# Attention stack with cross attention, six local layers and top-2 expert routing

A Trainium2 kernel in raw Bass, and a series of changes to it. Each change is traced through the code, then its result is given.

The kernel keeps 16 sequences of 128 × 128 activations in `x_all` and runs them through attention stages, six feed-forward layers with local attention, a causal and a cross-attention stage, and a mixture of eight experts. The attention stages take the sequences in pairs, one per lane `j`, and the expert stage takes four groups of four tiles. PE does products and transposes into the PSUM tensor `P`, VectorE and ScalarE evacuate it into `bufA`, `bufB`, `bufC` and smaller buffers, and GpSimd computes powers and part of the rotary products. The sync queue loads inputs, constants and weights. Each engine runs its own instruction stream, and only counting semaphores, whose expected values inside the loops are computed from the loop indices, order one engine against another.

## The inputs

The reference program's inputs, by name, type and shape:

~~~text
x: float32 [16, 128, 128]
ctx_1024: float32 [16, 128, 128]
L0_attn_Wq: float32 [128, 128]
L0_attn_bq: float32 [128]
L0_attn_Wk: float32 [128, 128]
L0_attn_bk: float32 [128]
L0_attn_Wv: float32 [128, 128]
L0_attn_bv: float32 [128]
L0_attn_temperature: float32 [16, 1, 1]
L0_xattn_W_qa: float32 [8, 128, 128]
L0_xattn_b_qa: float32 [8, 128]
L0_xattn_W_ka: float32 [8, 128, 128]
L0_xattn_b_ka: float32 [8, 128]
L0_xattn_W_va: float32 [8, 128, 128]
L0_xattn_b_va: float32 [8, 128]
L0_xattn_W_qt: float32 [8, 128, 128]
L0_xattn_b_qt: float32 [8, 128]
L0_xattn_W_kt: float32 [8, 128, 128]
L0_xattn_b_kt: float32 [8, 128]
L0_xattn_W_vt: float32 [8, 128, 128]
L0_xattn_b_vt: float32 [8, 128]
L0_xattn_W_o: float32 [8, 128, 128]
L0_xattn_b_o: float32 [8, 128]
L0_xattn_W_ffn: float32 [8, 128, 128]
L0_xattn_b_ffn: float32 [8, 128]
L0_xattn_gamma: float32 [8, 128]
L0_xattn_beta: float32 [8, 128]
L0_xattn_gating_factor: float32 [8]
L0_ffn_Wqkv: float32 [6, 128, 3072]
L0_ffn_q_scale: float32 [6, 64]
L0_ffn_k_scale: float32 [6, 64]
L0_ffn_Wo: float32 [6, 1024, 128]
L0_ffn_ln_g: float32 [6, 128]
L0_ffn_ln_b: float32 [6, 128]
L0_ffn_W1: float32 [6, 128, 682]
L0_ffn_b1: float32 [6, 682]
L0_ffn_W2: float32 [6, 341, 128]
L0_ffn_b2: float32 [6, 128]
L1_attn_w_qkv: float32 [128, 384]
L1_attn_b_qkv: float32 [384]
L1_attn_w_dense: float32 [128, 128]
L1_attn_b_dense: float32 [128]
L1_xattn_Wq: float32 [128, 128]
L1_xattn_Wk: float32 [128, 128]
L1_xattn_Wv: float32 [128, 128]
L1_ffn_gate_w: float32 [128, 8]
L1_ffn_gate_b: float32 [8]
L1_ffn_sh_w1: float32 [128, 512]
L1_ffn_sh_b1: float32 [512]
L1_ffn_sh_w2: float32 [512, 128]
L1_ffn_sh_b2: float32 [128]
L1_ffn_ew1: float32 [8, 128, 512]
L1_ffn_eb1: float32 [8, 512]
L1_ffn_ew2: float32 [8, 512, 128]
L1_ffn_eb2: float32 [8, 128]
~~~

## The kernel

This version passes the check below. Parts that the changes do not touch are left out, as marked.

~~~python
import numpy as np
import concourse.bass as bass
from concourse import mybir
from contextlib import ExitStack
from types import SimpleNamespace
fp32 = mybir.dt.float32
bf16 = mybir.dt.bfloat16
u32 = mybir.dt.uint32
ALU = mybir.AluOpType
ACT = mybir.ActivationFunctionType
AX = mybir.AxisListType
BATCH, T, D = 16, 128, 128
LANES = range(2)
PAIRS = BATCH // 2
EXPERT = 3
DEPTH, LH, LD = 6, 16, 64
INNER = LH * LD
HALF = int(D * 4 * 2 / 3)
HCH = [(c, min(128, HALF - c)) for c in range(0, HALF, 128)]
NE, EI = 8, 512
EPS = 1e-5
TILES = 4
GROUPS = BATCH // TILES
def program(nc, t, out):
    ctx = ExitStack()
    with ctx:
        def sb(name, shape, dt=fp32):
            return ctx.enter_context(nc.sbuf_tensor(name, shape, dt))
        def sem(name):
            return ctx.enter_context(nc.semaphore(name))
        def sems(prefix, names):
            return SimpleNamespace(**{n: sem(f"{prefix}_{n}") for n in names.split()})
        x_all = sb("x_all", [T, BATCH, D])
        x_base = sb("x_base", [T, BATCH, D])
        ctx_all = sb("ctx_all", [T, BATCH, D])
        ident = sb("ident", [128, 128])
        ident_bf = sb("ident_bf", [128, 128], bf16)
        shift = sb("shift", [128, 128])
        local_mask = sb("local_mask", [128, 512], bf16)
        causal_mask = sb("causal_mask", [128, 512], bf16)
        ones_row = sb("ones_row", [1, 128])
        const_eps = sb("const_eps", [128, 1])
        const_mhalf = sb("const_mhalf", [128, 2 * LH])
        expert_no = sb("expert_no", [128, TILES, NE])
        a_wkv = sb("a_wkv", [D, 2 * D])
        a_wq = sb("a_wq", [D, D])
        a_bias = sb("a_bias", [1, 3 * D])
        head_mask = sb("head_mask", [128, 4])
        head_temp = sb("head_temp", [128, 1])
        mask_temp = sb("mask_temp", [128, 4])
# ... lines 51 to 104 left out
        nrmT = cl
        idx = bufC[:, 1, 1472:1504].bitcast(u32).rearrange("p (t e) -> p t e", e=NE)
        P = ctx.enter_context(nc.psum_tensor("P", [128, 2, 2048], fp32))
        load = sems("load", "a x c m consts out")
        wt = [sem("layer_weights_even"), sem("layer_weights_odd")]
        setup = sems("setup", "const wT_ps wT temp gate_exp gate_1e ratio fold vals_b pad_c")
        gate_seen = sem("gate_seen")
        norm = sems("norm", "stats mv veps rstd")
        core = sems("core", "scores nb probs probsT probsT_act probsT_dve av rz o oT oT_sb proj")
# ... lines 114 to 118 left out
        y = sems("crs", "xT xT_sb qkv qkv_sb qkT qkT_sb sum x_done")
        m = sems("moe", "x2 x_in xT xT_sb logits lg nmax sub ex z rz prob top idx idxf den den_eps rden share hot w wT wT_sb "
                        "h g y acc x_done")
        CORE_B, CORE_C = BATCH, BATCH + DEPTH * BATCH
        NORM_B = 3 * BATCH
        NORM_C = NORM_B + DEPTH * BATCH
        NORM_D = NORM_C + 3 * BATCH
        block = ctx.enter_context(nc.Block())
        BY_ROW_8 = [4 * b + r for r in range(4) for b in range(2)]
        BY_ROW_16 = [4 * b + r for r in range(4) for b in range(4)]
        BY_ROW_LOCAL = [2 * b + r for r in range(2) for b in range(LH // 2)]
        def slots(ap, n, w):
            return ap.rearrange("p (s w) -> p s w", w=w)[:, 0:n, :]
        def cols(ap, n):
            return ap.unsqueeze(2).broadcast_to([ap.shape[0], ap.shape[1], n])
        def one(buf, n):
            return buf[:, bass.ds(n, 1), :].rearrange("p a d -> p (a d)")
        LAYER_DMAS = 8 + 3 * len(HCH)
        N_CONSTS, N_A, N_X, N_C, N_M = 11, 9, 22, 4, 8 + 2 * NE
        @block.sync
        def _(sp):
            for name, dst in [("ident", ident[:]), ("ident_bf", ident_bf[:]), ("head_mask", head_mask[:]),
                              ("x_cos", x_cos[:]), ("x_sin", x_sin[:]), ("shift", shift[:]),
                              ("local_mask", local_mask[:]), ("causal_mask", causal_mask[:]),
                              ("f_cos", f_cosb[:]), ("f_sin", f_sinb[:]), ("expert_no", expert_no[:])]:
                sp.dma_start(dst, t[name]).then_inc(load.consts, 16)
            sp.dma_start(x_all[:], t["x"].rearrange("b t d -> t b d")).then_inc(load.a, 16)
            sp.dma_start(ctx_all[:], t["ctx_1024"].rearrange("b t d -> t b d")).then_inc(load.a, 16)
            for k, wn in enumerate(["Wk", "Wv"]):
                sp.dma_start(a_wkv[:, k * D:(k + 1) * D], t["L0_attn_" + wn]).then_inc(load.a, 16)
            sp.dma_start(a_wq[:], t["L0_attn_Wq"]).then_inc(load.a, 16)
            for k, bn in enumerate(["bk", "bv", "bq"]):
                sp.dma_start(a_bias[:, k * D:(k + 1) * D], t["L0_attn_" + bn].unsqueeze(0)).then_inc(load.a, 16)
            temp = t["L0_attn_temperature"]
            sp.dma_start(head_temp[:], bass.AP(temp.tensor, 0, [[1, 16], [0, 8], [1, 1]])).then_inc(load.a, 16)
            for k, wn in enumerate(["qa", "qt", "ka", "kt", "va", "vt", "o", "ffn"]):
                sp.dma_start(xw_raw[:, k, :], t["L0_xattn_W_" + wn][EXPERT]).then_inc(load.x, 16)
                sp.dma_start(x_bias[:, k * D:(k + 1) * D], t["L0_xattn_b_" + wn][EXPERT:EXPERT + 1, :]).then_inc(load.x, 16)
            for k, wn in enumerate(["Wq", "Wk", "Wv"]):
                sp.dma_start(xw_raw[:, 8 + k, :], t["L1_xattn_" + wn]).then_inc(load.x, 16)
            sp.dma_start(gate_col[:], t["L0_xattn_gating_factor"][EXPERT:EXPERT + 1].partition_broadcast(128)).then_inc(load.x, 16)
            sp.dma_start(x_gamma[:], t["L0_xattn_gamma"][EXPERT].unsqueeze(1)).then_inc(load.x, 16)
            sp.dma_start(x_beta[:], t["L0_xattn_beta"][EXPERT].unsqueeze(1)).then_inc(load.x, 16)
            def layer(p, L):
                def pick(name):
                    ap = t["L0_ffn_" + name]
                    if isinstance(L, int):
                        return ap[L]
                    ap = ap[bass.ds(L, 1)]
                    return ap.rearrange("a b c -> (a b) c") if len(ap.shape) == 3 else ap.rearrange("a b -> (a b)")
                w2, b1 = pick("W2"), pick("b1")
                moves = [(f_wqkv[:, p, :], pick("Wqkv")),
# ... lines 171 to 177 left out
                for k, (lo, w) in enumerate(HCH):
                    moves.append((f_w2[0:w, p, k, :], w2[lo:lo + w, :]))
                    for s in range(2):
                        moves.append((f_b1[0:w, p, s, k:k + 1], b1[s * HALF + lo:s * HALF + lo + w].unsqueeze(1)))
                for dst, src in moves:
                    sp.dma_start(dst, src).then_inc(wt[p], 16)
                assert len(moves) == LAYER_DMAS
            layer(0, 0)
# ... lines 186 to 211 left out
        def _(pe):
            def project(dst, lhsT, rhs, bias_row, stop=True):
                pe.matmul(dst, ones_row[:], bias_row, start=True, stop=False, skip_group_check=True)
                return pe.matmul(dst, lhsT, rhs, start=False, stop=stop, skip_group_check=True)
            def transposes(j, src, n, at=0):
                for k in range(n):
                    ins = pe.transpose(P[:, j, (at + k) * 128:(at + k + 1) * 128],
                                       src[:, k * 128:(k + 1) * 128], ident[:])
                return ins
            def attend(cnt, n_blocks, order, per_head, width, slot, o_cols, vcol):
# ... lines 222 to 236 left out
                for j in LANES:
                    pe.wait_ge(core.o, cnt(j))
                    transposes(j, o_cols(j), len(order) * width // 128).then_inc(core.oT, 1)
            pe.wait_ge(load.consts, 16 * N_CONSTS)
            pe.wait_ge(load.x, 16 * N_X)
            for k in range(11):
                ins = pe.transpose(P[:, 0, k * 128:(k + 1) * 128], xw_raw[:, k, :], ident[:])
            ins.then_inc(setup.wT_ps, 1)
            pe.wait_ge(setup.const, 1)
            pe.wait_ge(load.a, 16 * N_A)
            pe.wait_ge(setup.wT, 1)
            with pe.Fori(0, PAIRS) as i:
                def cnt(j):
                    return 2 * i + j + 1
                def norm_cnt(k, j):
                    return 6 * i + 2 * k + j + 1
                for j in LANES:
                    pe.wait_ge(a.x_in, cnt(j))
                    pe.transpose(P[:, j, 0:128], xl[:, j, :], ident[:])
                    pe.transpose(P[:, j, 128:256], cl[:, j, :], ident[:]).then_inc(a.xT, 1)
                for j in LANES:
                    pe.wait_ge(a.xT_sb, cnt(j))
# ... lines 259 to 278 left out
                for j in LANES:
                    pe.wait_ge(a.oT_sb, cnt(j))
                    pe.transpose(P[:, j, 0:128], bufC[:, j, 0:128], ident[:]).then_inc(a.attn, 1)
                for j in LANES:
                    pe.wait_ge(a.x1, cnt(j))
                    pe.transpose(P[:, j, 0:128], xl[:, j, :], ident[:]).then_inc(x.xT, 1)
                for j in LANES:
                    pe.wait_ge(x.xT_sb, cnt(j))
# ... lines 287 to 311 left out
                for j in LANES:
                    pe.wait_ge(x.yn, cnt(j))
                    pe.transpose(P[:, j, 0:128], nrm[:, j, :], ident[:]).then_inc(x.ynT, 1)
                for j in LANES:
                    pe.wait_ge(x.ynT_sb, cnt(j))
                    project(P[:, j, 0:128], nrmT[:, j, :], xwT[:, 7, :], x_bias[:, 896:1024]).then_inc(x.ffn, 1)
            with pe.Fori(0, DEPTH // 2) as d2:
                for p in range(2):
                    pe.wait_ge(wt[p], 16 * LAYER_DMAS * (d2 + 1))
                    pe.sem_inc(gate_seen, 1)
                    with pe.Fori(0, PAIRS) as i:
                        def cnt(j):
                            return (2 * d2 + p) * BATCH + 2 * i + j + 1
                        def core_cnt(j):
                            return CORE_B + cnt(j)
                        for j in LANES:
                            pe.wait_ge(f.x_in, cnt(j))
                            pe.transpose(P[:, j, 0:128], xl[:, j, :], ident[:]).then_inc(f.xT, 1)
                        for j in LANES:
                            pe.wait_ge(f.xT_sb, cnt(j))
# ... lines 332 to 341 left out
                        def rotated(j, lo):
                            for k in range(8):
                                at = lo + k * 128
                                pe.matmul(P[:, j, at:at + 128], bufA[:, j, at:at + 128], ident[:],
                                          is_transpose=True, start=True, stop=False)
                                ins = pe.matmul(P[:, j, at:at + 128], bufC[:, j, at:at + 128], ident[:],
                                                is_transpose=True, start=False, stop=True)
                            return ins
# ... lines 350 to 376 left out
                        for j in LANES:
                            pe.wait_ge(f.xn, cnt(j))
                            pe.transpose(P[:, j, 0:128], nrm[:, j, :], ident[:]).then_inc(f.xnT, 1)
                        for j in LANES:
                            pe.wait_ge(f.xnT_sb, cnt(j))
# ... lines 382 to 387 left out
                        for j in LANES:
# ... lines 389 to 393 left out
                            ins.then_inc(f.ffn, 1)
            pe.wait_ge(load.c, 16 * N_C)
            with pe.Fori(0, PAIRS) as i:
                def cnt(j):
                    return 2 * i + j + 1
                def cau_cnt(j):
                    return CORE_C + 4 * i + j + 1
                def crs_cnt(j):
                    return CORE_C + 4 * i + 2 + j + 1
                def norm_cnt(k, j):
                    return NORM_C + 6 * i + 2 * k + j + 1
                for j in LANES:
                    pe.wait_ge(c.x_in, cnt(j))
                    pe.transpose(P[:, j, 0:128], xl[:, j, :], ident[:])
                    pe.transpose(P[:, j, 128:256], cl[:, j, :], ident[:]).then_inc(c.xT, 1)
                for j in LANES:
                    pe.wait_ge(c.xT_sb, cnt(j))
# ... lines 411 to 430 left out
                for j in LANES:
                    pe.wait_ge(c.x1, cnt(j))
                    pe.transpose(P[:, j, 0:128], xl[:, j, :], ident[:]).then_inc(y.xT, 1)
                for j in LANES:
                    pe.wait_ge(y.xT_sb, cnt(j))
# ... lines 436 to 449 left out
                attend(crs_cnt, 8, BY_ROW_8, 1, 16, 32, None, lambda h, k: 256 + h * 17)
            pe.wait_ge(load.m, 16 * N_M)
            with pe.Fori(0, GROUPS) as g:
                pe.wait_ge(m.x_in, g + 1)
# ... lines 454 to 461 left out
                def inner(e):
                    for k in range(EI // 128):
                        turn = e * (EI // 128) + k
                        if turn >= 4:
                            pe.wait_ge(m.g, g * 36 + turn - 3)
                        pe.matmul(P[:, 0, k * 512:(k + 1) * 512], m_w1[:, e, k * 128:(k + 1) * 128], xT,
                                  start=True, stop=True).then_inc(m.h, 1)
                def outer(e):
                    pe.wait_ge(m.g, g * 36 + 4 * e + 4)
                    if e >= 4:
                        pe.wait_ge(m.acc, g * (NE + 1) + e - 3)
                    bank = P[:, 1, (e % 4) * 512:(e % 4 + 1) * 512]
                    src = (bufA, bufB)[e % 2]
                    for q in range(TILES):
# ... lines 476 to 479 left out
                        for k in range(EI // 128):
                            ins = pe.matmul(dst, src[:, 0, k * 512 + q * 128:k * 512 + (q + 1) * 128], m_w2[:, e, k, :],
                                            start=e < NE and k == 0, stop=k == EI // 128 - 1)
                    ins.then_inc(m.y, 1)
                inner(0)
                pe.wait_ge(m.w, g + 1)
                for k in range(TILES):
                    ins = pe.transpose(P[0:NE, 1, 1536 + k * 128:1536 + (k + 1) * 128], bufC[:, 1, 1024 + k * NE:1024 + (k + 1) * NE], ident[:])
                ins.then_inc(m.wT, 1)
                pe.wait_ge(m.wT_sb, g + 1)
# ... lines 490 to 494 left out
        def _(dve):
            def hold():
                dve.sem_inc(gate_seen, 1)
            def moments(cnt, src, k):
                dve.bn_stats(st[:, k, :], src).then_inc(norm.stats, 1)
                dve.wait_ge(norm.stats, cnt)
                hold()
                dve.bn_aggr(mv[:, k, :], st[:, k, :]).then_inc(norm.mv, 1)
            def normalise(cnt, dst, src, k):
                dve.wait_ge(norm.rstd, cnt)
                return dve.tensor_scalar(dst, src, mv[:, k, 0:1], rstd[:, k, :], ALU.subtract, ALU.mult)
            def row_max(s, cnt, heads, keys):
                for j in LANES:
                    dve.wait_ge(s.scores, cnt(j))
                    dve.tensor_reduce(bias[:, j, 0:heads], slots(P[:, j, :], heads, keys), AX.X, ALU.max,
                                      negate=True).then_inc(s.nb, 1)
            def probs_half(cnt, n):
                for j in LANES:
                    dve.wait_ge(core.probsT, cnt(j))
                    dve.tensor_copy(bufC[:, j, n:2 * n], P[:, j, n:2 * n]).then_inc(core.probsT_dve, 1)
            def heads_out(cnt, heads, width, slot, dst):
                for j in LANES:
                    dve.wait_ge(core.av, cnt(j))
                    o = slots(P[:, j, :], heads, slot)
                    dve.reciprocal(rz[:, j, 0:heads], o[:, :, width]).then_inc(core.rz, 1)
                    dve.wait_ge(core.rz, cnt(j))
                    dve.tensor_tensor(dst(j).rearrange("p (h w) -> p h w", w=width), o[:, :, 0:width],
                                      cols(rz[:, j, 0:heads], width), ALU.mult).then_inc(core.o, 1)
            dve.memset(ones_row[:], 1.0)
            dve.memset(const_eps[:], EPS)
            dve.memset(const_mhalf[:], -0.5)
            dve.memset(vals[:], 1.0)
            dve.memset(pad[:], 0.0).then_inc(setup.const, 1)
            dve.sem_inc(x.x_done, 2)
            dve.sem_inc(f.x_done, 2)
            dve.sem_inc(y.x_done, 2)
            dve.sem_inc(m.x_done, 1)
            dve.wait_ge(load.consts, 16 * N_CONSTS)
            dve.wait_ge(load.a, 16 * N_A)
            dve.tensor_scalar(mask_temp[:], head_mask[:], head_temp[:, 0:1], None, ALU.mult).then_inc(setup.temp, 1)
            dve.wait_ge(setup.gate_exp, 1)
            dve.tensor_scalar(gate_1e[:], gate_e[:], 1.0, None, ALU.add).then_inc(setup.gate_1e, 1)
            dve.wait_ge(setup.gate_1e, 1)
            dve.reciprocal(ratio[:], gate_1e[:]).then_inc(setup.ratio, 1)
            dve.wait_ge(setup.ratio, 1)
            dve.tensor_scalar(x_cos[:, D:2 * D], x_cos[:, D:2 * D], ratio[:, 0:1], None, ALU.mult)
            dve.tensor_scalar(x_sin[:, D:2 * D], x_sin[:, D:2 * D], ratio[:, 0:1], None, ALU.mult).then_inc(setup.fold, 1)
            dve.wait_ge(setup.fold, 1)
            dve.wait_ge(setup.wT_ps, 1)
            dve.tensor_copy(xwT[:].rearrange("p k d -> p (k d)"), P[:, 0, 0:11 * 128]).then_inc(setup.wT, 1)
            with dve.Fori(0, PAIRS) as i:
                def cnt(j):
                    return 2 * i + j + 1
                def norm_cnt(k, j):
                    return 6 * i + 2 * k + j + 1
                for j in LANES:
                    dve.wait_ge(x.x_done, cnt(j))
                    dve.tensor_scalar(xl[:, j, :], one(x_all, 2 * i + j), 1.0, None, ALU.mult)
                    dve.tensor_scalar(cl[:, j, :], one(ctx_all, 2 * i + j), 1.0, None, ALU.mult).then_inc(a.x_in, 1)
                for j in LANES:
                    dve.wait_ge(a.xT, cnt(j))
                    dve.tensor_copy(xcT[:, j, :], P[:, j, 0:256]).then_inc(a.xT_sb, 1)
                row_max(a, cnt, 16, 128)
                for j in LANES:
# ... lines 559 to 563 left out
                    dve.tensor_tensor(slots(bufA[:, j, 768:896], 16, 8), slots(bufA[:, j, 640:768], 16, 8),
                                      cols(rz[:, j, :], 8), ALU.mult).then_inc(a.qn, 1)
                for j in LANES:
                    dve.wait_ge(a.oT, cnt(j))
# ... lines 568 to 578 left out
                for j in LANES:
# ... lines 580 to 582 left out
                    sn = x_sin[:].rearrange("p (s two) -> p s two", two=2)
                    dve.tensor_tensor(bufA[:, j, 0:512], P[:, j, 0:512], x_cos[:], ALU.mult)
                    for s in range(2):
                        ins = dve.tensor_tensor(t2[:, :, s], qk[:, :, 1 - s], sn[:, :, s], ALU.mult)
                    ins.then_inc(x.rope, 1)
                    dve.wait_ge(x.rope, cnt(j))
# ... lines 589 to 603 left out
                for j in LANES:
                    dve.wait_ge(x.ynT, cnt(j))
                    dve.tensor_scalar(nrmT[:, j, :], P[:, j, 0:128], x_gamma[:, 0:1], x_beta[:, 0:1],
                                      ALU.mult, ALU.add).then_inc(x.ynT_sb, 1)
                for j in LANES:
                    dve.wait_ge(x.ffn, cnt(j))
# ... lines 610 to 619 left out
            with dve.Fori(0, DEPTH // 2) as d2:
                for p in range(2):
# ... lines 622 to 630 left out
                    with dve.Fori(0, PAIRS) as i:
                        def cnt(j):
                            return (2 * d2 + p) * BATCH + 2 * i + j + 1
                        def core_cnt(j):
                            return CORE_B + cnt(j)
                        def heads(ap):
                            return ap.rearrange("p (h w) -> p h w", w=LD)
                        def table(tab, k, lo, w):
                            return tab[:, p, k, lo:lo + w].unsqueeze(1).broadcast_to([T, LH, w])
                        for j in LANES:
                            dve.wait_ge(f.x_done, cnt(j))
                            dve.tensor_scalar(xl[:, j, :], one(x_all, 2 * i + j), 1.0, None, ALU.mult).then_inc(f.x_in, 1)
                        for j in LANES:
                            dve.wait_ge(f.xT, cnt(j))
                            dve.tensor_copy(xcT[0:64, j, 0:T], P[0:64, j, 0:T])
                            dve.tensor_copy(xcT[64:128, j, 1:T], P[64:128, j, 0:T - 1]).then_inc(f.xT_sb, 1)
                        for j in LANES:
# ... lines 648 to 657 left out
                            dve.wait_ge(f.ss, cnt(j))
                            dve.tensor_scalar(sumsq_g[:, j, :], sumsq[:, j, :], 1e-24, None, ALU.max).then_inc(f.ssg, 1)
                        for j in LANES:
                            dve.wait_ge(f.rn, cnt(j))
                            kn = heads(bufB[:, j, 0:INNER])
                            dve.tensor_tensor(kn, heads(P[:, j, INNER:2 * INNER]), cols(rnorm[:, j, LH:], LD),
                                              ALU.mult).then_inc(f.kn, 1)
                            dve.wait_ge(f.kn, cnt(j))
                            dve.tensor_tensor(heads(bufA[:, j, INNER:2 * INNER]), kn, table(f_cos, 1, 0, LD),
                                              ALU.mult).then_inc(f.t1k, 1)
                        for j in LANES:
                            dve.wait_ge(core.scores, core_cnt(j))
# ... lines 670 to 672 left out
                            dve.tensor_tensor(bias[:, j, :].rearrange("p (r b) -> p r b", r=2), negmax[:, j, :].rearrange("p (r b) -> p r b", r=2),
                                              rnorm[:, j, 0:LH].rearrange("p (b r) -> p r b", r=2), ALU.mult).then_inc(core.nb, 1)
                        probs_half(core_cnt, 1024)
                        heads_out(core_cnt, LH, LD, 128, lambda j: bufB[:, j, 0:INNER])
# ... lines 677 to 688 left out
                        for j in LANES:
                            dve.wait_ge(f.xnT, cnt(j))
                            dve.tensor_scalar(nrmT[:, j, :], P[:, j, 0:128], f_ln[:, p, 0:1], f_ln[:, p, 1:2],
                                              ALU.mult, ALU.add).then_inc(f.xnT_sb, 1)
                        for j in LANES:
                            dve.wait_ge(f.gl, cnt(j))
# ... lines 695 to 707 left out
                def cnt(j):
                    return 2 * i + j + 1
                def cau_cnt(j):
                    return CORE_C + 4 * i + j + 1
                def crs_cnt(j):
                    return CORE_C + 4 * i + 2 + j + 1
                def norm_cnt(k, j):
                    return NORM_C + 6 * i + 2 * k + j + 1
# ... lines 716 to 752 left out
                    dve.wait_ge(y.sum, cnt(j))
                    moments(norm_cnt(2, j), res[:, j, :], j)
                for j in LANES:
                    normalise(norm_cnt(2, j), one(x_all, 2 * i + j), res[:, j, :], j).then_inc(y.x_done, 1)
            dve.wait_ge(y.x_done, BATCH + 2)
            lg, ex, prob, top, idxf, hot1, hot2, w = (
                bufC[:, 1, 1024 + 32 * k:1056 + 32 * k].rearrange("p (t e) -> p t e", e=NE) for k in (1, 2, 3, 4, 5, 6, 7, 0))
            nmax, z, zr, den, rden = (bufC[:, 1, 1408 + 4 * k:1412 + 4 * k] for k in range(5))
            share = bufC[:, 1, 1440:1448].rearrange("p (t e) -> p t e", e=2)
            xg = bufC[:, 0, 0:512]
            acc = bufB[:, 1, 0:512]
            x2 = bufB[:, 1, 512:1024]
            with dve.Fori(0, GROUPS) as g:
                dve.wait_ge(m.x_done, TILES * g + 1)
                dve.tensor_scalar(xg.rearrange("p (t d) -> p t d", d=D), x_all[:, bass.ds(g * TILES, TILES), :], 1.0, None,
                                  ALU.mult).then_inc(m.x_in, 1)
                dve.wait_ge(m.xT, g + 1)
                dve.tensor_copy(bufC[:, 0, 512:1024], P[:, 0, 0:512]).then_inc(m.xT_sb, 1)
                dve.tensor_scalar(x2, xg, 2.0, None, ALU.mult).then_inc(m.x2, 1)
                dve.wait_ge(m.logits, g + 1)
                dve.tensor_copy(lg, P[:, 1, 0:TILES * NE].rearrange("p (t e) -> p t e", e=NE)).then_inc(m.lg, 1)
                dve.wait_ge(m.lg, g + 1)
                dve.tensor_reduce(nmax, lg, AX.X, ALU.max, negate=True).then_inc(m.nmax, 1)
                dve.wait_ge(m.nmax, g + 1)
                dve.tensor_tensor(lg, lg, cols(nmax, NE), ALU.add).then_inc(m.sub, 1)
                dve.wait_ge(m.ex, g + 1)
                dve.tensor_reduce(z, ex, AX.X, ALU.add).then_inc(m.z, 1)
                dve.wait_ge(m.z, g + 1)
                dve.reciprocal(zr, z).then_inc(m.rz, 1)
                dve.wait_ge(m.rz, g + 1)
                dve.tensor_tensor(prob, ex, cols(zr, NE), ALU.mult).then_inc(m.prob, 1)
                dve.wait_ge(m.prob, g + 1)
                hold()
                for k in range(TILES):
                    ins = dve.max(top[:, k, :], prob[:, k, :])
                ins.then_inc(m.top, 1)
                dve.wait_ge(m.top, g + 1)
                hold()
                for k in range(TILES):
                    ins = dve.max_index(idx[:, k, :], top[:, k, :], prob[:, k, :])
                ins.then_inc(m.idx, 1)
                dve.wait_ge(m.idx, g + 1)
                dve.tensor_copy(idxf, idx).then_inc(m.idxf, 1)
                dve.tensor_tensor(den, top[:, :, 0], top[:, :, 1], ALU.add).then_inc(m.den, 1)
                dve.wait_ge(m.den, g + 1)
                dve.tensor_scalar(den, den, 1e-9, None, ALU.add).then_inc(m.den_eps, 1)
                dve.wait_ge(m.den_eps, g + 1)
                dve.reciprocal(rden, den).then_inc(m.rden, 1)
                dve.wait_ge(m.rden, g + 1)
                dve.tensor_tensor(share, top[:, :, 0:2], cols(rden, 2), ALU.mult).then_inc(m.share, 1)
                dve.wait_ge(m.idxf, g + 1)
                for k, hot in enumerate((hot1, hot2)):
                    dve.tensor_tensor(hot, expert_no[:], idxf[:, :, k:k + 1].broadcast_to([128, TILES, NE]), ALU.is_equal).then_inc(m.hot, 1)
                dve.wait_ge(m.share, g + 1)
                for k, hot in enumerate((hot1, hot2)):
                    dve.wait_ge(m.hot, 4 * g + 1 + k)
                    dve.tensor_tensor(hot, hot, share[:, :, k:k + 1].broadcast_to([128, TILES, NE]), ALU.mult).then_inc(m.hot, 1)
                dve.wait_ge(m.hot, 4 * g + 4)
                dve.tensor_tensor(w, hot1, hot2, ALU.add).then_inc(m.w, 1)
                dve.wait_ge(m.wT, g + 1)
                dve.tensor_copy(bufC[0:NE, 1, 0:512], P[0:NE, 1, 1536:2048]).then_inc(m.wT_sb, 1)
                dve.wait_ge(m.w, g + 1)
                dve.wait_ge(m.x2, g + 1)
                for e in range(NE + 1):
                    last = x2 if e == 0 else acc
                    bank = P[:, 1, (e % 4) * 512:(e % 4 + 1) * 512]
                    dve.wait_ge(m.y, g * (NE + 1) + e + 1)
                    if e > 0:
                        dve.wait_ge(m.acc, g * (NE + 1) + e)
                    if e == NE:
                        ins = dve.tensor_tensor(acc, bank, acc, ALU.add)
                    else:
                        for k in range(TILES):
                            tk = slice(k * D, (k + 1) * D)
                            ins = dve.scalar_tensor_tensor(acc[:, tk], bank[:, tk], w[:, k, e:e + 1], last[:, tk], ALU.mult, ALU.add)
                    ins.then_inc(m.acc, 1)
                dve.wait_ge(m.acc, (g + 1) * (NE + 1))
                for k in range(TILES):
                    moments(NORM_D + g * TILES + k + 1, acc[:, k * D:(k + 1) * D], k)
                for k in range(TILES):
                    normalise(NORM_D + g * TILES + k + 1, one(x_all, g * TILES + k), acc[:, k * D:(k + 1) * D], k).then_inc(m.x_done, 1)
        @block.gpsimd
        def _(pool):
            def inv_std(cnt, k):
                pool.wait_ge(norm.mv, cnt)
                pool.tensor_tensor(veps[:, k, :], mv[:, k, 1:2], const_eps[:], ALU.add).then_inc(norm.veps, 1)
                pool.wait_ge(norm.veps, cnt)
                pool.tensor_tensor(rstd[:, k, :], veps[:, k, :], const_mhalf[:, 0:1], ALU.pow).then_inc(norm.rstd, 1)
            pool.wait_ge(setup.const, 1)
            with pool.Fori(0, PAIRS) as i:
                for k in range(3):
                    for j in LANES:
                        inv_std(6 * i + 2 * k + j + 1, j)
            with pool.Fori(0, DEPTH // 2) as d2:
                for p in range(2):
                    with pool.Fori(0, PAIRS) as i:
                        def cnt(j):
                            return (2 * d2 + p) * BATCH + 2 * i + j + 1
                        for j in LANES:
                            pool.wait_ge(f.ssg, cnt(j))
                            pool.tensor_tensor(rnorm[:, j, :], sumsq_g[:, j, :], const_mhalf[:], ALU.pow).then_inc(f.rn, 1)
                        for j in LANES:
                            pool.wait_ge(f.kn, cnt(j))
                            kn = bufB[:, j, 0:INNER].rearrange("p (h w) -> p h w", w=LD)
                            t2 = bufC[:, j, INNER:2 * INNER].rearrange("p (h w) -> p h w", w=LD)
                            for s in range(2):
                                ins = pool.tensor_tensor(t2[:, :, 32 * s:32 * s + 32], kn[:, :, 32 - 32 * s:64 - 32 * s],
                                                         f_sin[:, p, 1, 32 * s:32 * s + 32].unsqueeze(1).broadcast_to([T, LH, 32]), ALU.mult)
                            ins.then_inc(f.t2k, 1)
                        for j in LANES:
                            inv_std(NORM_B + cnt(j), j)
            with pool.Fori(0, PAIRS) as i:
                for k in range(3):
                    for j in LANES:
                        inv_std(NORM_C + 6 * i + 2 * k + j + 1, j)
            with pool.Fori(0, GROUPS) as g:
                for k in range(TILES):
                    inv_std(NORM_D + g * TILES + k + 1, k)
        @block.scalar
        def _(act):
            def exps(s, cnt, heads, keys, dst, scale=None, src=lambda n, keys: n * keys):
                for j in LANES:
                    act.wait_ge(s.nb, cnt(j))
                    for n in range(heads):
                        at = src(n, keys)
                        ins = act.activation(dst[:, j, n * keys:(n + 1) * keys], P[:, j, at:at + keys], ACT.Exp,
                                             bias=bias[:, j, n:n + 1], scale=1.0 if scale is None else scale(j, n))
                    ins.then_inc(s.probs, 1)
            def copy(dst, src, scale=1.0):
                return act.activation(dst, src, ACT.Copy, scale=scale)
            def probs_half(cnt, n):
                for j in LANES:
                    act.wait_ge(core.probsT, cnt(j))
                    copy(bufC[:, j, 0:n], P[:, j, 0:n]).then_inc(core.probsT_act, 1)
            def block_copy(done, ready, cnt, dst, src):
                for j in LANES:
                    act.wait_ge(ready, cnt(j))
                    copy(dst(j), src(j)).then_inc(done, 1)
            act.wait_ge(load.x, 16 * N_X)
            act.activation(gate_e[:], gate_col[:], ACT.Exp, scale=-1.0).then_inc(setup.gate_exp, 1)
            act.wait_ge(setup.temp, 1)
            act.wait_ge(setup.const, 1)
            with act.Fori(0, PAIRS) as i:
                def cnt(j):
                    return 2 * i + j + 1
                def norm_cnt(k, j):
                    return 6 * i + 2 * k + j + 1
# ... lines 900 to 917 left out
                        def cnt(j):
                            return (2 * d2 + p) * BATCH + 2 * i + j + 1
                        def core_cnt(j):
                            return CORE_B + cnt(j)
# ... lines 922 to 944 left out
            with act.Fori(0, PAIRS) as i:
                def cnt(j):
                    return 2 * i + j + 1
                def cau_cnt(j):
                    return CORE_C + 4 * i + j + 1
                def crs_cnt(j):
                    return CORE_C + 4 * i + 2 + j + 1
                def norm_cnt(k, j):
                    return NORM_C + 6 * i + 2 * k + j + 1
# ... lines 954 to 964 left out
                    copy(slots(pad[:, j, 1280:1536], 8, 32)[:, :, 0:16], slots(P[:, j, 128:256], 8, 16))
                    copy(slots(vals[:, j, 256:392], 8, 17)[:, :, 0:16], slots(P[:, j, 256:384], 8, 16)).then_inc(y.qkv_sb, 1)
                block_copy(y.qkT_sb, y.qkT, cnt, lambda j: bufB[:, j, 0:512], lambda j: P[:, j, 0:512])
                exps(core, crs_cnt, 8, 128, bufA, src=lambda n, keys: n // 2 * 512 + n % 2 * keys)
                probs_half(crs_cnt, 512)
            act.wait_ge(load.m, 16 * N_M)
            with act.Fori(0, GROUPS) as g:
                act.wait_ge(m.sub, g + 1)
                act.activation(bufC[:, 1, 1088:1120], bufC[:, 1, 1056:1088], ACT.Exp).then_inc(m.ex, 1)
                for e in range(NE + 1):
                    if e >= 2:
                        act.wait_ge(m.y, g * (NE + 1) + e - 1)
                    for k in range(EI // 128):
                        turn = e * (EI // 128) + k
                        act.wait_ge(m.h, g * 36 + turn + 1)
                        act.activation((bufA, bufB)[e % 2][:, 0, k * 512:(k + 1) * 512], P[:, 0, k * 512:(k + 1) * 512],
                                       ACT.Gelu_apprx_tanh, bias=m_b1[:, e, k:k + 1]).then_inc(m.g, 1)
def constants():
    import ml_dtypes
    tok = np.arange(T, dtype=np.float32)
    hd = 16
    inv = (1.0 / 10000.0 ** (np.arange(0, hd, 2, dtype=np.float32) / hd)).astype(np.float32)
    fr = tok[:, None] * inv[None, :]
    emb = np.concatenate([fr, fr], -1)
    sign = np.where(np.arange(hd) % 2 == 0, -1.0, 1.0)
    fold = np.repeat([0.25, 0.25, 1.0, 1.0], D)[None, :]
    x_cos = np.tile(np.cos(emb), (1, 4 * D // hd)) * fold
    x_sin = np.tile(np.sin(emb) * sign, (1, 4 * D // hd)) * fold
    half = np.arange(0, LD, 2, dtype=np.float32)
    inv = (1.0 / 10000.0 ** (half / LD)).astype(np.float32)
    fr = tok[:, None] * inv[None, :]
    emb = np.concatenate([fr, fr], -1)
    base = (half + 0.4 * LD) / (1.4 * LD)
    scale = base[None, :] ** ((tok - T // 2) / 16.0)[:, None]
    scale = np.concatenate([scale, scale], -1)
    sign = np.where(np.arange(LD) < LD // 2, -1.0, 1.0)
    f_cos = np.stack([8.0 * np.cos(emb) * scale, np.cos(emb) / scale], 1)
    f_sin = np.stack([8.0 * np.sin(emb) * sign * scale, np.sin(emb) * sign / scale], 1)
    q, k = np.arange(T)[:, None], np.arange(T)[None, :]
    local = (k <= q) & (q <= k + 32) & (k // 32 >= q // 32 - 1)
    low = np.float32(-1e30)
    return {
        "ident": np.eye(128, dtype=np.float32),
        "ident_bf": np.eye(128, dtype=np.float32).astype(ml_dtypes.bfloat16),
        "shift": np.eye(128, k=1, dtype=np.float32),
        "local_mask": np.tile(np.where(local, 0, low), (1, 4)).astype(ml_dtypes.bfloat16),
        "causal_mask": np.tile(np.where(k <= q, 0, low), (1, 4)).astype(ml_dtypes.bfloat16),
        "head_mask": (np.arange(128)[:, None] % 32 // 8 == np.arange(4)[None, :]).astype(np.float32),
        "x_cos": x_cos.astype(np.float32), "x_sin": x_sin.astype(np.float32),
        "f_cos": f_cos.astype(np.float32), "f_sin": f_sin.astype(np.float32),
        "expert_no": np.tile(np.arange(NE, dtype=np.float32), (128, TILES, 1)),
    }
def kernel(**inputs):
    import concourse.bacc as bacc
    from concourse.bass_utils import run_bass_kernel_spmd as run
    nc = bacc.Bacc("TRN2", target_bir_lowering=False, num_devices=1)
    arrays, args = {}, {}
    for name, value in [*inputs.items(), *constants().items()]:
        a = np.ascontiguousarray(value)
        arrays[f"in_{name}"] = a
        args[name] = nc.dram_tensor(f"in_{name}", a.shape, mybir.dt.from_np(a.dtype), kind="ExternalInput").ap()
    out = nc.dram_tensor("out_x", (BATCH, T, D), fp32, kind="ExternalOutput").ap()
    program(nc, args, out)
    return run(nc, [arrays], core_ids=[0]).results[0]["out_x"]
~~~

## The check

Each version is built for the chip and then run in the instruction-level simulator with its race detector on. The run must end, and the outputs must be finite and agree with the reference within bounds. A version can fail by a data race (a PSUM bank conflict among them), a semaphore race, a deadlock, NaN or inf, wrong values, a read of memory that it has not written, or a refusal by the build. The simulator fills memory that was never written with NaN and refuses most reads of bytes that still belong to an earlier tile.

## Change 1, to the kernel above

~~~diff
--- before.py
+++ after.py
@@ -531,6 +531,9 @@
             dve.sem_inc(m.x_done, 1)
             dve.wait_ge(load.consts, 16 * N_CONSTS)
             dve.wait_ge(load.a, 16 * N_A)
+            dve.tensor_copy(local_mask[:], bufB[:, 0, 0:512])
+            dve.tensor_copy(causal_mask[:], bufB[:, 0, 512:1024])
+            dve.tensor_copy(ident_bf[:], ident[:])
             dve.tensor_scalar(mask_temp[:], head_mask[:], head_temp[:, 0:1], None, ALU.mult).then_inc(setup.temp, 1)
             dve.wait_ge(setup.gate_exp, 1)
             dve.tensor_scalar(gate_1e[:], gate_e[:], 1.0, None, ALU.add).then_inc(setup.gate_1e, 1)
~~~

The change adds three `dve.tensor_copy` instructions to the setup, which write `local_mask` and `causal_mask` from `bufB[:, 0, 0:1024]` and `ident_bf` from `ident`. Two things are to be checked: whether `bufB[:, 0, 0:1024]` holds the two masks when the copies read it, and whether every reader of `local_mask`, `causal_mask` and `ident_bf` is ordered after the copies.

The copies stand behind two waits. `dve.wait_ge(load.consts, 16 * N_CONSTS)` counts 11 transfers, which put the masks straight into `local_mask[:]` and `causal_mask[:]` in bf16. `dve.wait_ge(load.a, 16 * N_A)` counts 9 transfers into `x_all`, `ctx_all`, `a_wkv`, `a_wq`, `a_bias` and `head_temp`. Neither set names `bufB`, nor does any other printed transfer, and the five memsets ahead fill `ones_row`, `const_eps`, `const_mhalf`, `vals` and `pad`.

The other engines are held back. ScalarE's loops stand behind `act.wait_ge(setup.temp, 1)`, raised by the `mask_temp` instruction queued after the copies. GpSimd's first loop waits for `norm.mv`, which VectorE's `moments` raises later still. PE has no SBUF write port, as the Trainium skill's SBUF page states. The first copy therefore reads `bufB[:, 0, 0:512]` before anything has filled it.

For the readers, PE's attention loops follow `pe.wait_ge(setup.wT, 1)`, raised after the copies. That order only ensures that they would see the damage: the masks already loaded are replaced by whatever `bufB` held, on a chip as well.

Verdict: it reads memory that it has not written, or goes out of bounds.

Result: the version read memory that it had not written, or went out of bounds.

~~~text
RuntimeError: Attempt to read data for sbuf tensor bufB (id: 60) accessed memory that's uninitialized
~~~

## Change 2, to the kernel above

~~~diff
--- before.py
+++ after.py
@@ -2,7 +2,6 @@
 import concourse.bass as bass
 from concourse import mybir
 from contextlib import ExitStack
-from types import SimpleNamespace
 fp32 = mybir.dt.float32
 bf16 = mybir.dt.bfloat16
 u32 = mybir.dt.uint32
@@ -21,6 +20,9 @@
 EPS = 1e-5
 TILES = 4
 GROUPS = BATCH // TILES
+class Signals:
+    def __init__(self, named):
+        self.__dict__.update(named)
 def program(nc, t, out):
     ctx = ExitStack()
     with ctx:
@@ -29,7 +31,7 @@
         def sem(name):
             return ctx.enter_context(nc.semaphore(name))
         def sems(prefix, names):
-            return SimpleNamespace(**{n: sem(f"{prefix}_{n}") for n in names.split()})
+            return Signals({n: sem(f"{prefix}_{n}") for n in names.split()})
         x_all = sb("x_all", [T, BATCH, D])
         x_base = sb("x_base", [T, BATCH, D])
         ctx_all = sb("ctx_all", [T, BATCH, D])
@@ -134,12 +136,12 @@
         def one(buf, n):
             return buf[:, bass.ds(n, 1), :].rearrange("p a d -> p (a d)")
         LAYER_DMAS = 8 + 3 * len(HCH)
-        N_CONSTS, N_A, N_X, N_C, N_M = 11, 9, 22, 4, 8 + 2 * NE
+        N_CONSTS, N_A, N_X, N_C, N_M = 10, 9, 22, 4, 8 + 2 * NE
         @block.sync
         def _(sp):
-            for name, dst in [("ident", ident[:]), ("ident_bf", ident_bf[:]), ("head_mask", head_mask[:]),
+            for name, dst in [("ident", ident[:]), ("head_mask", head_mask[:]),
                               ("x_cos", x_cos[:]), ("x_sin", x_sin[:]), ("shift", shift[:]),
-                              ("local_mask", local_mask[:]), ("causal_mask", causal_mask[:]),
+                              ("local_mask", bufB[:, 0, 0:512]), ("causal_mask", bufB[:, 0, 512:1024]),
                               ("f_cos", f_cosb[:]), ("f_sin", f_sinb[:]), ("expert_no", expert_no[:])]:
                 sp.dma_start(dst, t[name]).then_inc(load.consts, 16)
             sp.dma_start(x_all[:], t["x"].rearrange("b t d -> t b d")).then_inc(load.a, 16)
@@ -531,6 +533,9 @@
             dve.sem_inc(m.x_done, 1)
             dve.wait_ge(load.consts, 16 * N_CONSTS)
             dve.wait_ge(load.a, 16 * N_A)
+            dve.tensor_copy(local_mask[:], bufB[:, 0, 0:512])
+            dve.tensor_copy(causal_mask[:], bufB[:, 0, 512:1024])
+            dve.tensor_copy(ident_bf[:], ident[:])
             dve.tensor_scalar(mask_temp[:], head_mask[:], head_temp[:, 0:1], None, ALU.mult).then_inc(setup.temp, 1)
             dve.wait_ge(setup.gate_exp, 1)
             dve.tensor_scalar(gate_1e[:], gate_e[:], 1.0, None, ALU.add).then_inc(setup.gate_1e, 1)
@@ -980,7 +985,6 @@
                         act.activation((bufA, bufB)[e % 2][:, 0, k * 512:(k + 1) * 512], P[:, 0, k * 512:(k + 1) * 512],
                                        ACT.Gelu_apprx_tanh, bias=m_b1[:, e, k:k + 1]).then_inc(m.g, 1)
 def constants():
-    import ml_dtypes
     tok = np.arange(T, dtype=np.float32)
     hd = 16
     inv = (1.0 / 10000.0 ** (np.arange(0, hd, 2, dtype=np.float32) / hd)).astype(np.float32)
@@ -1005,10 +1009,9 @@
     low = np.float32(-1e30)
     return {
         "ident": np.eye(128, dtype=np.float32),
-        "ident_bf": np.eye(128, dtype=np.float32).astype(ml_dtypes.bfloat16),
         "shift": np.eye(128, k=1, dtype=np.float32),
-        "local_mask": np.tile(np.where(local, 0, low), (1, 4)).astype(ml_dtypes.bfloat16),
-        "causal_mask": np.tile(np.where(k <= q, 0, low), (1, 4)).astype(ml_dtypes.bfloat16),
+        "local_mask": np.tile(np.where(local, 0, low), (1, 4)).astype(np.float32),
+        "causal_mask": np.tile(np.where(k <= q, 0, low), (1, 4)).astype(np.float32),
         "head_mask": (np.arange(128)[:, None] % 32 // 8 == np.arange(4)[None, :]).astype(np.float32),
         "x_cos": x_cos.astype(np.float32), "x_sin": x_sin.astype(np.float32),
         "f_cos": f_cos.astype(np.float32), "f_sin": f_sin.astype(np.float32),
~~~

The change loads the masks as fp32 into `bufB`, has VectorE write `local_mask`, `causal_mask` and `ident_bf` by copies, and replaces `SimpleNamespace` with `Signals`. Two things are to be checked: whether `N_CONSTS` equals the number of transfers that increment `load.consts`, and whether the copies come before every reader of the three bf16 buffers and every later writer of `bufB[:, 0, 0:1024]`.

The load list now names `ident`, `head_mask`, `x_cos`, `x_sin`, `shift`, `local_mask`, `causal_mask`, `f_cos`, `f_sin` and `expert_no`: ten transfers, each adding 16 to `load.consts`. With `N_CONSTS` at 10 the waits ask for 160, which is reached only when all ten have landed. Each fp32 mask is 128 × 512 and fills its own half of `bufB[:, 0, 0:1024]`. `Signals` exposes the same keys as attributes.

The copies follow that wait and precede the `mask_temp` instruction on VectorE, whose queue is strict FIFO by the Trainium skill's PSUM page. PE's attention loops stand behind `pe.wait_ge(setup.wT, 1)`, raised by the `xwT` copy, the sixth VectorE instruction after the three copies. VectorE's own loops follow that copy in its queue, and GpSimd's block names none of the three buffers.

ScalarE writes `bufB` in loops behind `act.wait_ge(setup.temp, 1)`, raised by `mask_temp` and so after the copies have read. VectorE's own writes to `bufB` come behind its wait on `setup.fold`, which a VectorE instruction after the copies raises, GpSimd only reads it as `kn`, and no other printed transfer names it. In bf16, 0 and 1 are exact and -1e30 still masks.

Verdict: it passes the check.

Result: the version passed the check.

## Change 3, to the kernel above

~~~diff
--- before.py
+++ after.py
@@ -812,9 +812,8 @@
                 dve.wait_ge(m.wT, g + 1)
                 dve.tensor_copy(bufC[0:NE, 1, 0:512], P[0:NE, 1, 1536:2048]).then_inc(m.wT_sb, 1)
                 dve.wait_ge(m.w, g + 1)
-                dve.wait_ge(m.x2, g + 1)
                 for e in range(NE + 1):
-                    last = x2 if e == 0 else acc
+                    last = xg if e == 0 else acc
                     bank = P[:, 1, (e % 4) * 512:(e % 4 + 1) * 512]
                     dve.wait_ge(m.y, g * (NE + 1) + e + 1)
                     if e > 0:
~~~

The change makes the first expert's accumulation into `acc` start from `xg` instead of `x2`, and drops the wait on `m.x2`. Two things are to be checked: whether `xg` has the value that the sum in `acc` must start from, and whether `bufC[:, 0, 0:512]` keeps the group's input, with its write complete, until the `e == 0` instructions read it.

At the top of a group `xg` receives the slice of `x_all` times 1.0, and `dve.tensor_scalar(x2, xg, 2.0, None, ALU.mult)` makes `x2` twice that. Call the group's input x and the weighted expert outputs plus the last bank S. The kernel above starts from `x2`, so `acc` ends as 2x + S. With `last = xg` at `e == 0` it ends as x + S.

`moments` and `normalise` then work on `acc`. Normalisation removes a common factor, but x alone is halved while S is not, so the share of S against x doubles. The result goes to `x_all` for every tile of all four groups.

The storage itself is safe. `xg` is `bufC[:, 0, 0:512]`; the transposed input goes to `bufC[:, 0, 512:1024]` and the transposed weights to `bufC[0:NE, 1, 0:512]`, which are other columns and the other lane. Its write is complete, since PE starts on `m.x_in` and VectorE has waited for `m.xT`. The missing wait guards a buffer that is no longer read. Every output row is therefore normalised from the wrong sum.

Verdict: it gives wrong values.

Result: the version gave wrong values.

~~~text
output 0 (16, 128, 128): relative error 3.104e-01 (under 2e-2 is asked for); farthest at (14, 105, 111): 2.6881463527679443 for 4.314318656921387
~~~
